# A change to a kernel

A Trainium2 kernel in raw Bass. Each change is traced through the code before it is run; then its result is given, and at the end why.

## The inputs

From the reference program:

~~~python
kernel_name = 'mk_prb_d1_jaxref_r2_779b83'
~~~

The reference program's inputs, by name, type and shape:

~~~text
L0_attn_x: float32 [8, 1024, 512]
L0_attn_ln_w: float32 [512]
L0_attn_ln_b: float32 [512]
L0_attn_in_proj_w: float32 [2320, 512]
L0_attn_conv_w: float32 [1280, 4]
L0_attn_conv_b: float32 [1280]
L0_attn_A_log: float32 [16]
L0_attn_D: float32 [16]
L0_attn_dt_bias: float32 [16]
L0_attn_gamma: float32 [1024]
L0_attn_out_proj_w: float32 [512, 1024]
L0_ffn_w_qr: float32 [4, 512]
L0_ffn_w_kvr: float32 [4, 512]
L0_ffn_w_q: float32 [4, 512, 512]
L0_ffn_w_kv: float32 [4, 1024, 512]
L0_ffn_w_out: float32 [4, 512, 512]
L0_ffn_null_kv: float32 [2, 4, 8, 1, 64]
L0_ffn_null_token: float32 [1, 1, 512]
~~~

## The kernel

This version passes the check below. Parts that the changes do not touch are left out, as marked.

~~~python
from contextlib import ExitStack
import concourse.bass as bass
from concourse import mybir
from concourse.alu_op_type import AluOpType as ALU
ACT = mybir.ActivationFunctionType
AX = mybir.AxisListType
F32 = mybir.dt.float32
F16 = mybir.dt.float16
I32 = mybir.dt.int32
P = 128
NB, L, D = 8, 1024, 512
T = NB * L
KD = D // P
DI, NS, NH, HD = 1024, 128, 16, 64
# ... lines 15 to 19 left out
CK = BLK // P
NBLK = T // BLK
NCH = NBLK * CK
# ... lines 23 to 31 left out
WS = 64.0
# ... lines 33 to 41 left out
CW = (WC + NH) // NC5
NSM = 2 * G + NH
# ... lines 44 to 48 left out
    def wait_ge(self, sem, n):
        if self.seen.get(sem.name, 0) < n:
            self.eng.wait_ge(sem, n)
            self.seen[sem.name] = n
class Tally:
    def __init__(self, sem):
        self.sem, self.n = sem, 0
    def up(self):
        self.n += 1
        return self.sem, 1
    def now(self):
        return self.sem, self.n
# ... lines 61 to 87 left out
def make_plan():
# ... lines 89 to 97 left out
    def front(i):
# ... lines 99 to 108 left out
        for ct in range(NCT):
            yield ("conv", i, ct)
            yield 2.6
            if ct == 1:
                yield ("cum", i)
# ... lines 114 to 120 left out
    def back(i):
        for c in range(CK):
# ... lines 123 to 131 left out
            yield ("inter", ch)
# ... lines 133 to 139 left out
            yield ("intra", ch)
            yield 3.4
            yield ("root", ch)
# ... lines 143 to 148 left out
    plan.append(("bias",))
# ... lines 150 to 154 left out
    plan.append(("proj_a", NCH - 1))
    plan.append(("proj_b", NCH - 1))
    plan.append(("mamba_done",))
# ... lines 158 to 255 left out
    plan.append(("attention",))
# ... lines 257 to 288 left out
class Sems:
    def __init__(self, sem):
        def two(name):
            return [sem(f"{name}{j}") for j in range(2)]
        self.const = sem("const_in")
        self.small, self.stage = sem("small_in"), two("stage_in")
        self.id16 = self.a_exp = self.zb = sem("prep_act")
        self.half = self.scales = self.lnb = self.ones = sem("prep_dve")
        self.whi_m, self.wlo_m = sem("w_high"), sem("w_low")
        self.wb_mm, self.wb, self.rb_mm, self.rb = sem("wbias_mm"), sem("wbias"), sem("rbias_mm"), sem("rbias")
        self.x_in, self.var, self.r1, self.v2, self.r2, self.q2 = (
            sem(s) for s in ("x_in", "var", "rsd1", "var2", "rsd2", "q2"))
        self.xn, self.hi, self.xh, self.sum, self.xl = (sem(s) for s in ("xn", "row_hi", "xh", "skip_sum", "xl"))
        self.turned, self.xT, self.skip_out, self.row_out = (sem(s) for s in ("x_turned", "xT", "skip_out", "row_out"))
        self.lg_mm, self.lg, self.sct, self.score = (sem(s) for s in ("lg_mm", "lg", "score_tanh", "score"))
        self.ex0, self.ex1, self.da, self.halo0 = (sem(s) for s in ("ex_arg", "ex", "dt_a", "halo_zero"))
        self.conv_mm, self.raw, self.halo, self.cv0, self.conv = (
            sem(s) for s in ("conv_mm", "raw", "halo", "tap0", "conv"))
# ... lines 307 to 314 stand in the diff
        self.inter_mm, self.yi, self.yd, self.st_mm, self.new, self.m = (
            sem(s) for s in ("inter_mm", "y_inter", "y_skip", "state_mm", "state", "mask"))
        self.w_mm, self.y2, self.yz, self.sq, self.ms, self.rt = (
            sem(s) for s in ("intra_mm", "y_intra", "y_gated", "square", "mean_sq", "root"))
        self.yh, self.yl, self.yt_mm, self.yT, self.o_mm, self.o = (
            sem(s) for s in ("y_high", "y_low", "y_turned", "yT", "o_mm", "o"))
        self.sk_in, self.acc_out = two("skip_in"), two("skip_acc_out")
        self.dve, self.act = sem("dve_own"), sem("act_own")
        self.pool_set, self.zero_out, self.kb_id = (sem(s) for s in ("pool_set", "zero_out", "kb_id"))
        self.wst, self.wsc, self.wlo = two("wst_in"), sem("w_scaled"), sem("w_lo")
        self.null_kv, self.nv = two("null_in"), sem("nulls")
        self.topk_mm, self.topk, self.rank_out, self.cnt = (sem(s) for s in ("topk_mm", "topk", "rank_out", "cnt"))
        self.rbc, self.slot, self.gat = two("rank_in"), sem("slot"), [sem(f"gat_in{j}") for j in range(RT)]
        self.gt_mm, self.qs, self.xr = sem("rows_turned"), sem("row_score"), sem("rowsT")
# ... lines 329 to 339 left out
def program(nc, x, w_in, ln_w, ln_b, conv_w, conv_b, a_log, d_skip, dt_bias, gamma, w_out,
            w_route, wq, wkv, wo, null_k, null_v, null_tok, consts, out):
    ctx = ExitStack()
    with ctx:
        S = Sems(lambda name: ctx.enter_context(nc.semaphore(name)))
# ... lines 345 to 350 left out
        cum_d = scratch("cum", (NBLK, NH, BLK), F32)
# ... lines 352 to 355 left out
        def sb(stack, name, shape, dt):
            return stack.enter_context(nc.sbuf_tensor(name, shape, dt))
        def sb2(stack, name, shape, dt, n=2):
            return [sb(stack, f"{name}{i}", shape, dt) for i in range(n)]
# ... lines 360 to 365 left out
        mam = ExitStack()
        with mam:
# ... lines 368 to 375 left out
            dt_b = sb(mam, "dt_b", [P, NH], F32)
            a_neg = sb(mam, "a_neg", [P, NH], F32)
            d_bc = sb(mam, "d_bc", [P, NH], F32)
# ... lines 379 to 385 left out
            xhT = sb2(mam, "xhT", [P, 2, KD, BLK], F16)
            stats = sb(mam, "stats", [P, CK, 6], F32)
            mv = sb(mam, "mv", [P, CK, 2], F32)
            nrm = sb(mam, "nrm", [P, 6, CK], F32)
            prep = ExitStack()
            with prep:
                lw = sb(prep, "lw", [P, KD], F32)
                lb = sb(prep, "lb", [P, KD], F32)
                gm = sb(prep, "gm", [P, KI], F32)
                lb_bc = sb(prep, "lb_bc", [P, KD, P], F32)
                bias_bc = sb(prep, "bias_bc", [P, WC + NH], F32)
                al = sb(prep, "al", [P, NH], F32)
                w_routes = sb(prep, "w_routes", [P, KD, 2 * G], F32)
                wout_f = sb(prep, "wout_f", [P, KI, D], F32)
                stage = sb2(prep, "stage", [P, KD, CW], F32)
                lw64 = sb(prep, "lw64", [P, KD], F32)
# ... lines 402 to 408 stand in the diff
            halo = sb(mam, "halo", [P, NCT, TAPS - 1], F32)
            cv = sb2(mam, "cv", [P, BLK], F32)
            xsT = sb2(mam, "xsT", [P, NCT, BLK], F32)
            bc = sb(mam, "bc", [P, NH, P], F32)
            de = sb(mam, "de", [P, NH, P], F32)
            skipb = sb2(mam, "skipb", [P, D], F32)
            xdt = sb(mam, "xdt", [P, NH, HD], F32)
            dxs = sb(mam, "dxs", [P, NH, HD], F32)
            xw = sb(mam, "xw", [P, NH, HD], F32)
            state = sb2(mam, "state", [P, NH, HD], F32)
            btok = sb(mam, "btok", [P, P], F32)
            gmask = sb(mam, "gmask", [P, P], F32)
            decs = sb(mam, "decs", [P, 3, NH], F32)
            zs = sb(mam, "zs", [P, DI], F32)
            yb = sb(mam, "yb", [P, NH, HD], F32)
# ... lines 424 to 427 left out
        wst = sb2(ctx, "wst", [P, KD, SC], F32)
        rbc = sb2(ctx, "rbc", [P, L], F16)
        rjunk = sb(ctx, "rjunk", [P, L], F16)
        slot_f = sb(ctx, "slot_f", [P, RT], F32)
        slot_i = sb2(ctx, "slot_i", [P, RT], I32)
        gat = sb2(ctx, "gat", [P, ROW], F32, RT)
        kb = sb2(ctx, "kb", [P, H, NK], F16)
        vhi = sb2(ctx, "vhi", [P, KT, H, DH + 1], F16)
        nkf = sb2(ctx, "nkf", [DH, H], F32)
        nkl = sb2(ctx, "nkl", [DH, 2, H], F16)
        nvf = sb2(ctx, "nvf", [H, DH + 1], F32)
        nvd = sb(ctx, "nvd", [H, H, DH + 1], F32)
        nvb = sb2(ctx, "nvb", [96, H, DH + 1], F16)
        pnm = sb(ctx, "pnm", [P, QT, 104], F16)
        res = sb2(ctx, "res", [P, D], F32)
# ... lines 443 to 454 left out
        qscore = sb2(ctx, "qscore", [P, QT], F32)
        xq = sb(ctx, "xq", [P, 2 * KD, NQ], F16)
        xk = sb(ctx, "xk", [P, 2 * KD, NK], F16)
        qa = sb2(ctx, "qa", [P, H, NQ], F16)
        qb = sb(ctx, "qb", [P, H, NQ], F16)
        ka = sb2(ctx, "ka", [P, H, KW], F16)
        vlo = sb2(ctx, "vlo", [P, KT, H, DH], F16)
# ... lines 462 to 465 left out
        pf = sb2(ctx, "pf", [P, KT, NQ], F32)
        ph = sb2(ctx, "ph", [P, 2, KT, NQ], F16, LAG + 1)
        rden = sb(ctx, "rden", [P, H, QT], F32)
        of = sb2(ctx, "of", [P, QT, DH], F32)
        ohl = sb(ctx, "ohl", [P, 2, QT, D], F16)
        oT = sb2(ctx, "oT", [P, 2 * KD, P], F16)
        accb = sb2(ctx, "accb", [P, D], F32)
# ... lines 473 to 477 left out
        psum = {
            "stage": lambda n: [("single", S.wb, n + 1)],
            "bias": lambda: [("single", S.rb, c + 1) for c in range(NCT)],
# ... lines 481 to 483 left out
            "cum": lambda i: [("single", S.cum, i + 1), ("single", S.cumT, i + 1)],
# ... lines 485 to 487 left out
            "last_turn": lambda: [("pair", S.yT, NCH)],
            "inter": lambda ch: [("pair", S.yi, ch + 1)],
            "state": lambda ch: [("pair", S.new, ch + 1)],
            "proj_a": lambda ch: [("single", S.o, ch + 1)],
            "intra": lambda ch: [("pair", S.y2, ch + 1)],
# ... lines 493 to 515 left out
        def bank(*step, n=0):
            return seats[step][n][0]
        def given_back(*step, n=0):
            return seats[step][n][1] or (S.const, 16)
        pe, ve, ac, po, sp = nc.tensor, nc.vector, nc.scalar, nc.gpsimd, nc.sync
# ... lines 521 to 526 left out
        def tensor_engine():
# ... lines 528 to 539 left out
            def bias():
                q.wait_ge(S.wb, NC5)
                for c in range(NCT):
                    q.wait_ge(*given_back("bias", n=c))
                    pe.transpose(bank("bias", n=c)[:, 0:P], bias_bc[:, DI + c * P:DI + (c + 1) * P], id32).then_inc(S.rb_mm, 1)
# ... lines 545 to 576 left out
            def cum(i):
                xr = dts[:, 0, :].rearrange("p (c h) -> p c h", c=CK)
                q.wait_ge(S.da, i + 1)
                q.wait_ge(*given_back("cum", i))
                bk = bank("cum", i)
                for c in range(CK):
                    ins = pe.matmul(bk[:, c * NH:(c + 1) * NH], upper, xr[:, c, :], start=True, stop=True)
                ins.then_inc(S.cum_mm, 1)
                q.wait_ge(*given_back("cum", i, n=1))
                bk = bank("cum", i, n=1)
                for c in range(CK):
                    ins = pe.matmul(bk[0:NH, c * P:(c + 1) * P], xr[:, c, :], upper, start=True, stop=True)
                ins.then_inc(S.cumT_mm, 1)
            def open_(ch):
                i, c = divmod(ch, CK)
# ... lines 592 to 594 left out
                px = bank("open", ch)
                for k in range(KI):
                    ins = pe.transpose(px[:, k * P:(k + 1) * P], xs[:, k, cs], id32)
                ins.then_inc(S.px, 1)
# ... lines 599 to 602 left out
            def z(ch, j):
                i, c = divmod(ch, CK)
# ... lines 605 to 623 left out
            def last_turn():
                turn_y(NCH - 1, "last_turn")
            def inter(ch):
                i, c = divmod(ch, CK)
                cs, xs = slice(c * P, (c + 1) * P), xsT[i % 2]
                b, first = divmod(ch, TPS)
                if first:
                    q.wait_ge(S.new, ch)
                else:
                    q.wait_ge(S.st0, b + 1)
                q.wait_ge(*given_back("inter", ch))
                pi, sf = bank("inter", ch), state[ch % 2][:].rearrange("p h d -> p (h d)")
# ... lines 636 to 646 left out
            def proj(ch, half):
                bk = bank("proj_a", ch)
                for k in range(half * KI // 2, (half + 1) * KI // 2):
# ... lines 650 to 659 left out
            def intra(ch):
                q.wait_ge(S.m, ch + 1)
                q.wait_ge(S.xdt, ch + 1)
                q.wait_ge(*given_back("intra", ch))
                pw = bank("intra", ch)
                for h in range(NH):
                    ins = pe.matmul(pw[:, h * HD:(h + 1) * HD], de[:, h, :], xdt[:, h, :], start=True, stop=True)
                ins.then_inc(S.w_mm, 1)
            def mamba_done():
                q.wait_ge(S.o, NCH)
            def attention():
# ... lines 671 to 731 left out
            def max_(n, k):
                u = n % 2
                qt, h2 = divmod(k, H // 2)
# ... lines 735 to 789 left out
            def outs(n, qt, half):
                wh, wl = wts[n // NB % 2]
                bk, o_ = bank("out_a", n, qt), oT[qt % 2]
                for k in range(half * KD // 2, (half + 1) * KD // 2):
# ... lines 794 to 803 left out
            does = {"prep": prep, "stage": stage_, "bias": bias, "weights_ready": weights_ready, "turn": turn,
                    "logits": logits, "conv": conv, "cum": cum, "open": open_, "z": z, "gate": gate,
                    "last_turn": last_turn, "inter": inter, "state": state_, "proj_a": proj_a, "proj_b": proj_b,
                    "intra": intra, "mamba_done": mamba_done, "attention": attention, "rank_in": rank_in,
# ... lines 808 to 813 left out
        def vector_engine():
            q = Queue(ve)
            own = Tally(S.dve)
            ve.memset(neghalf[:], -0.5).then_inc(S.half, 1)
            q.wait_ge(S.const, 16)
            def prep():
# ... lines 820 to 826 left out
                ve.tensor_copy(lb_bc[:], lb[:].unsqueeze(2).to_broadcast([P, KD, P])).then_inc(S.lnb, 1)
                q.wait_ge(S.lnb, 3)
                q.wait_ge(S.whi_m, 1)
                ve.scalar_tensor_tensor(slo[:, :, 0:2 * G], w_routes[:], WS, shi[:, :, 0:2 * G], ALU.mult, ALU.subtract)
                for k in range(KI):
                    q.wait_ge(S.whi_m, k + 2)
                    ve.scalar_tensor_tensor(olo[:, k, :], wout_f[:, k, :], gm64[:, k:k + 1], ohi[:, k, :],
                                            ALU.mult, ALU.subtract)
            def stage_(n):
# ... lines 836 to 839 left out
                for k in range(KD):
                    q.wait_ge(S.whi_m, 1 + KI + KD * n + (2 * k + 2 if last else k + 1))
                    ins = ve.scalar_tensor_tensor(wlo[:, k, n * CW:n * CW + w], s[:, k, 0:w], lw64[:, k:k + 1],
                                                  whi[:, k, n * CW:n * CW + w], ALU.mult, ALU.subtract)
                    if last:
                        ins = ve.scalar_tensor_tensor(slo[:, k, 2 * G:], s[:, k, w:CW], lw64[:, k:k + 1],
                                                      shi[:, k, 2 * G:], ALU.mult, ALU.subtract)
                ins.then_inc(S.wlo_m, 1)
            def bias():
# ... lines 849 to 852 left out
                ve.scalar_tensor_tensor(z_bias[0:1, :], bias_bc[32:33, 0:DI], WS, z_bias[32:33, :], ALU.mult, ALU.subtract)
                ve.tensor_tensor(dt_b[:], dt_b[:], bias_bc[:, WC:], ALU.add)
                for c in range(NCT):
                    q.wait_ge(S.rb_mm, c + 1)
                    ve.tensor_copy(raw_bias[:, c:c + 1], bank("bias", n=c)[:, 0:1]).then_inc(S.rb, 1)
# ... lines 858 to 861 left out
            def stat0(i):
# ... lines 863 to 869 left out
                ve.tensor_scalar(t0, var, EPS, None, ALU.add).then_inc(S.var, 1)
            def stat1(i):
# ... lines 872 to 876 left out
                ve.tensor_scalar(v2, v2, EPS, None, ALU.add).then_inc(S.v2, 1)
# ... lines 878 to 880 left out
            def norm(i, c):
# ... lines 882 to 885 left out
                ve.tensor_scalar(xn[:], xin[:, c, :], mean[:, c:c + 1], r1[:, c:c + 1], ALU.subtract, ALU.mult).then_inc(S.xn, 1)
            def low(i, c):
                q.wait_ge(S.xh, CK * i + c + 1)
                ve.scalar_tensor_tensor(xh[:, 1, :], xn[:], r2[:, c:c + 1], xh[:, 0, :], ALU.mult, ALU.subtract).then_inc(S.xl, 1)
            xr, ex, sq, s2, pl = (dts[:, j, :].rearrange("p (c h) -> p c h", c=CK) for j in range(5))
            def logits(i):
                b, half = divmod(i, 2)
                q.wait_ge(S.lg_mm, i + 1)
                sm = bank("logits", i)[:, 0:CK * NSM].rearrange("p (c n) -> p c n", c=CK)
                for c in range(CK):
                    ve.tensor_scalar(logit[:, half * CK + c, b, :], sm[:, c, 0:2 * G], q2[:, c:c + 1], 1.0 / WS, ALU.mult, ALU.mult)
                ve.scalar_tensor_tensor(xr, sm[:, :, 2 * G:], 1.0 / WS, dt_b[:].unsqueeze(1).to_broadcast([P, CK, NH]),
                                        ALU.mult, ALU.add).then_inc(S.lg, 1)
                q.wait_ge(S.lg, i + 1)
            def dt(i):
                half = i % 2
                sc = rowt[:, :, D:ROW]
                q.wait_ge(S.sct, i + 1)
                ve.tensor_scalar(sc, sc, 0.5, 0.5, ALU.mult, ALU.add).then_inc(S.score, 1)
                ve.scalar_tensor_tensor(ex, xr, -1.0, xr, ALU.mult, ALU.max).then_inc(S.ex0, 1)
                q.wait_ge(S.ex1, i + 1)
                ve.tensor_scalar(sq, ex, 2.0, None, ALU.add).then_inc(*own.up())
# ... lines 908 to 915 left out
                for j in range(15, 1, -2):
                    q.wait_ge(*own.now())
                    ve.scalar_tensor_tensor(pl, pl, 2.0 / j, s2, ALU.add, ALU.mult).then_inc(*own.up())
                q.wait_ge(*own.now())
                ve.scalar_tensor_tensor(pl, pl, 2.0, sq, ALU.add, ALU.mult).then_inc(*own.up())
                q.wait_ge(*own.now())
                d_ = dt_t[i % 2]
                ve.scalar_tensor_tensor(d_[:], xr, 0.0, pl, ALU.max, ALU.add).then_inc(*own.up())
                q.wait_ge(*own.now())
                ve.tensor_tensor(xr, d_[:], a_neg[:].unsqueeze(1).to_broadcast([P, CK, NH]), ALU.mult).then_inc(S.da, 1)
                if half == 0:
                    q.wait_ge(S.halo, NCT * i)
                    ve.memset(halo[:], 0.0).then_inc(S.halo0, 1)
            def silu(i, ct):
                t, x_ = NCT * i + ct, xsT[i % 2]
                q.wait_ge(S.th, t + 1)
                ve.scalar_tensor_tensor(x_[:, ct, :], x_[:, ct, :], 1.0, cv[ct % 2][:], ALU.add, ALU.mult).then_inc(S.xs, 1)
            def conv(i, ct):
                r_, c_ = raw[ct % 2], cv[ct % 2]
                q.wait_ge(S.cv0, NCT * i + ct + 1)
                for t in range(1, TAPS - 1):
                    ve.scalar_tensor_tensor(c_[:], r_[:, t:t + BLK], taps[:, ct, t:t + 1], c_[:], ALU.mult, ALU.add).then_inc(*own.up())
                    q.wait_ge(*own.now())
                t = TAPS - 1
                ve.scalar_tensor_tensor(c_[:], r_[:, t:t + BLK], taps[:, ct, t:t + 1], c_[:], ALU.mult, ALU.add).then_inc(S.conv, 1)
                if ct:
# ... lines 942 to 949 stand in the diff
                if ch % TPS == 0:
                    q.wait_ge(S.inter_mm, ch)
                    q.wait_ge(S.sd, ch)
                    ve.memset(state[ch % 2][:], 0.0).then_inc(S.st0, 1)
# ... lines 954 to 960 stand in the diff
                ve.tensor_tensor(xdt[:], p3, dt_t[u][:, c, :].unsqueeze(2).to_broadcast([P, NH, HD]), ALU.mult).then_inc(S.xdt, 1)
                q.wait_ge(S.yd, ch)
                ve.tensor_tensor(dxs[:], p3, d_bc[:].unsqueeze(2).to_broadcast([P, NH, HD]), ALU.mult).then_inc(S.dxs, 1)
                q.wait_ge(S.g, ch + 1)
                q.wait_ge(S.btok, ch + 1)
                ve.tensor_tensor(gmask[:], bank("open", ch, n=1)[:, P:2 * P], upper, ALU.mult).then_inc(S.gm, 1)
            def sz(ch, j):
                zj = zs[:, j * 512:(j + 1) * 512]
                q.wait_ge(S.zt, 2 * ch + j + 1)
                ve.scalar_tensor_tensor(zj, zj, 1.0, bank("z", ch, j)[:], ALU.add, ALU.mult).then_inc(S.zs, 1)
            def split_low(ch):
                q.wait_ge(S.yh, ch + 1)
                ve.scalar_tensor_tensor(yhl[:, 1, :], yb[:].rearrange("p h d -> p (h d)"), yn[:, 2:3], yhl[:, 0, :],
                                        ALU.mult, ALU.subtract).then_inc(S.yl, 1)
# ... lines 975 to 978 left out
                    split_low(ch - 1)
            def gate(ch):
                sz(ch, 1)
            def inter(ch):
                i, c = divmod(ch, CK)
                q.wait_ge(S.inter_mm, ch + 1)
                q.wait_ge(S.ec, i + 1)
                q.wait_ge(S.yl, ch)
                ve.tensor_tensor(yb[:], bank("inter", ch)[:].rearrange("p (h d) -> p h d", h=NH),
                                 ecum[i % 2][:, c, :].unsqueeze(2).to_broadcast([P, NH, HD]), ALU.mult).then_inc(S.yi, 1)
            def state_(ch):
                new = state[(ch + 1) % 2]
                q.wait_ge(S.st_mm, ch + 1)
                q.wait_ge(S.sd, ch + 1)
# ... lines 993 to 999 stand in the diff
                q.wait_ge(S.sk_in[ch % 2], 16 * (ch // 2 + 1))
                ve.scalar_tensor_tensor(sk[:], bank("proj_a", ch)[:], 1.0 / WS, sk[:], ALU.mult, ALU.add).then_inc(S.o, 1)
            def intra(ch):
                yf = yb[:].rearrange("p h d -> p (h d)")
                q.wait_ge(S.w_mm, ch + 1)
                q.wait_ge(S.yd, ch + 1)
                ve.tensor_tensor(yb[:], yb[:], bank("intra", ch)[:].rearrange("p (h d) -> p h d", h=NH), ALU.add).then_inc(S.y2, 1)
                q.wait_ge(S.y2, ch + 1)
                q.wait_ge(S.zs, 2 * ch + 2)
                ve.scalar_tensor_tensor(yf, yf, 0.5 / WS, zs[:], ALU.mult, ALU.mult).then_inc(S.yz, 1)
            def root(ch):
                q.wait_ge(S.sq, ch + 1)
                ve.tensor_scalar(yn[:, 1:2], yn[:, 0:1], 1.0 / DI, EPS, ALU.mult, ALU.add).then_inc(S.ms, 1)
            def last_turn():
                split_low(NCH - 1)
            def mamba_done():
                q.wait_ge(S.o, NCH)
            def attention():
                q.wait_ge(S.pool_set, 1)
                q.wait_ge(S.kb_id, 2)
            def nulls(g):
# ... lines 1021 to 1026 left out
                ve.tensor_tensor(nl[:, 1, :], nk[:], nl[:, 0, :], ALU.subtract)
                ve.tensor_tensor(nvd[:], nv[:].unsqueeze(1).to_broadcast([H, H, DH + 1]),
                                 cst[0:H, C_ID:C_ID + H].unsqueeze(2).to_broadcast([H, H, DH + 1]), ALU.mult).then_inc(*own.up())
# ... lines 1030 to 1033 left out
                ve.tensor_tensor(nb[64:64 + H], nvd[:], nb[0:H], ALU.subtract).then_inc(S.nv, 1)
# ... lines 1035 to 1043 left out
            def bit(n):
# ... lines 1045 to 1049 left out
                ve.tensor_scalar(junk[:], lg[:], cand.bitcast(F32), 0.0, ALU.is_ge, ALU.add, accum_out=num[:, 1:2]).then_inc(*own.up())
# ... lines 1051 to 1054 left out
            def ranks():
                val = found.bitcast(F32)
                q.wait_ge(*own.now())
                ve.tensor_scalar(gt[:], lg[:], val, 0.0, ALU.is_gt, ALU.add, accum_out=num[:, 1:2])
                ve.tensor_scalar(eq[:], lg[:], val, None, ALU.is_equal).then_inc(*own.up())
                q.wait_ge(*own.now())
                ve.tensor_tensor(num[:, 2:3], ks, num[:, 1:2], ALU.subtract)
                ve.tensor_tensor_scan(rk[:], eq[:], zero[:], 0.0, ALU.add, ALU.add).then_inc(*own.up())
# ... lines 1063 to 1065 left out
                ve.tensor_tensor(gt[:], gt[:], eq[:], ALU.add).then_inc(*own.up())
                q.wait_ge(*own.now())
                ve.tensor_tensor_scan(rk[:], gt[:], zero[:], 0.0, ALU.add, ALU.add).then_inc(*own.up())
                q.wait_ge(*own.now())
                ve.tensor_copy(rk16[:], rk[:]).then_inc(S.topk, 1)
            def slots():
                ve.scalar_tensor_tensor(eq[:], rk[:], cst[0:NR, C_BASE:C_BASE + 1], gt[:], ALU.add, ALU.mult).then_inc(S.topk, 1)
# ... lines 1073 to 1078 left out
                ve.tensor_reduce(cnt[:], selt[:].rearrange("p c (b j) -> p c b j", b=NB)[:, :, :, 0:G], AX.X, ALU.add).then_inc(*own.up())
# ... lines 1080 to 1083 left out
                ve.tensor_tensor(idx0, idx0, none[:], ALU.add).then_inc(*own.up())
# ... lines 1085 to 1091 left out
            def rank(n, kind):
                q.wait_ge(S.rbc[kind], 16 * (n + 1))
                for j in range(KT if kind else QT):
                    ve.tensor_scalar(rjunk[:], rbc[kind][:], cst[:, C_J + j:C_J + j + 1], 0.0, ALU.is_le, ALU.add,
                                     accum_out=slot_f[:, kind * QT + j:kind * QT + j + 1]).then_inc(*own.up())
                    q.wait_ge(*own.now())
                if kind:
                    for j in range(RT):
                        q.wait_ge(S.gat[j], 16 * (n - 1))
                    ve.tensor_scalar(slot_i[n % 2][:], slot_f[:], float(n % NB * L), None, ALU.add).then_inc(S.slot, 1)
# ... lines 1102 to 1110 left out
            def low_queries(n, e):
                qa_, bk = qa[n % 2], bank("q", n, e)
                q.wait_ge(S.qa, KD * n + e + 1)
                for a in range(2):
                    ins = ve.scalar_tensor_tensor(qa_[DH:P, 2 * e + a, :], bk[a * DH:(a + 1) * DH, :], 1.0 / WS,
                                                  qa_[0:DH, 2 * e + a, :], ALU.mult, ALU.subtract)
                ins.then_inc(S.qlo, 1)
            def low_keys(n, e2):
# ... lines 1119 to 1121 left out
                for a in range(2):
                    src = bk[a * DH:(a + 1) * DH, :].rearrange("p (e t) -> p e t", e=2)
                    hs = slice(4 * e2 + a, 4 * e2 + a + 3, 2)
                    ins = ve.scalar_tensor_tensor(kb_[0:DH, hs, :], src, 1.0 / WS, ka_[0:DH, hs, 0:NK], ALU.mult, ALU.subtract)
# ... lines 1126 to 1142 left out
            def vlow(n, j):
# ... lines 1144 to 1147 left out
                ve.scalar_tensor_tensor(vlo[u][:, j, :, :], src, kscore[:, j:j + 1], vhi[u][:, j, :, 0:DH],
                                        ALU.mult, ALU.subtract).then_inc(S.vlo, 1)
            def max_(n, k):
                qt, h2 = divmod(k, H // 2)
# ... lines 1152 to 1159 left out
            def shift(n):
# ... lines 1161 to 1163 left out
                ve.scalar_tensor_tensor(pnl[:], shift_, MS, snl[:], ALU.mult, ALU.add).then_inc(S.pn0, 1)
# ... lines 1165 to 1168 left out
                ve.tensor_tensor(pnm[:, :, 32:32 + H], pnl[:], pnm[:, :, 0:H], ALU.subtract).then_inc(S.pnm, 1)
# ... lines 1170 to 1176 left out
            def score(n, h):
                p_, f = ph[h % (LAG + 1)], pf[h % 2]
                q.wait_ge(S.ph, H * n + h + 1)
                ve.tensor_tensor(p_[:, 1, 0], f[:, 0], p_[:, 0, 0], ALU.subtract).then_inc(S.plv, 1)
            def value(n, h):
# ... lines 1182 to 1189 left out
                ve.tensor_tensor(of[h % 2][:], o3[:, :, 0:DH], rden[:, h, :].unsqueeze(2).to_broadcast([P, QT, DH]),
                                 ALU.mult).then_inc(S.of, 1)
            def add_up(b, c, total):
                q.wait_ge(*own.now())
                ve.scalar_tensor_tensor(accb[c % 2][:], total, cnt[:, c, b:b + 1], accb[c % 2][:], ALU.mult,
                                        ALU.add).then_inc(S.tot[c % 2], 1)
            def merge(b, c):
                s, k = gres[c % 2], TPS // 2 * b + c // 2
                q.wait_ge(S.gres[c % 2], 16 * (HELD_FILLS + G * (k + 1)))
                ve.tensor_tensor(s[0], s[0], s[1], ALU.add)
                ve.tensor_tensor(s[2], s[2], s[3], ALU.add).then_inc(*own.up())
                q.wait_ge(*own.now())
                ve.tensor_tensor(s[0], s[0], s[2], ALU.add).then_inc(*own.up())
                q.wait_ge(S.acc_in[c % 2], 16 * (k + 1))
                add_up(b, c, s[0])
            def held_(c):
                s = gres[c % 2]
                q.wait_ge(S.gres[c % 2], 16 * (G - 1) * (c // 2 + 1))
                ve.tensor_tensor(held[c], s[0], s[1], ALU.add).then_inc(*own.up())
                q.wait_ge(*own.now())
                ve.tensor_tensor(held[c], held[c], s[2], ALU.add).then_inc(S.held, 1)
            def last_rows():
                b = NB - 1
                for c in range(TPS):
                    q.wait_ge(S.gres[c // G], 16 * (HELD_FILLS + G * (TPS // 2 * b + 1)))
                    ve.tensor_tensor(held[c], held[c], gres[c // G][c % G], ALU.add).then_inc(*own.up())
                    q.wait_ge(S.acc_in[c % 2], 16 * (TPS // 2 * b + c // 2 + 1))
                    add_up(b, c, held[c])
            does = {"prep": prep, "stage": stage_, "bias": bias, "weights_ready": weights_ready, "stat0": stat0,
                    "stat1": stat1, "stat2": stat2, "norm": norm, "low": low, "logits": logits, "dt": dt,
                    "silu": silu, "conv": conv, "cum": cum, "open": open_, "z": z, "gate": gate, "inter": inter,
                    "state": state_, "proj_b": proj_b, "intra": intra, "root": root, "last_turn": last_turn,
                    "mamba_done": mamba_done, "attention": attention, "nulls": nulls, "rank_in": rank_in, "bit": bit,
# ... lines 1223 to 1228 left out
        def scalar_engine():
# ... lines 1230 to 1233 left out
            def prep():
                q.wait_ge(S.small, 16 * 10)
                ac.activation(a_neg[:], al[:], ACT.Exp).then_inc(S.a_exp, 1)
                q.wait_ge(S.scales, 2)
                ac.mul(shi[:, :, 0:2 * G], w_routes[:], WS).then_inc(S.whi_m, 1)
                for k in range(KI):
                    ac.activation(ohi[:, k, :], wout_f[:, k, :], ACT.Copy, scale=gm64[:, k:k + 1]).then_inc(S.whi_m, 1)
            def stage_(n):
# ... lines 1242 to 1246 left out
                for k in range(KD):
                    ac.activation(whi[:, k, n * CW:n * CW + w], s[:, k, 0:w], ACT.Copy, scale=lw64[:, k:k + 1]).then_inc(S.whi_m, 1)
                    if n == NC5 - 1:
                        ac.activation(shi[:, k, 2 * G:], s[:, k, w:CW], ACT.Copy, scale=lw64[:, k:k + 1]).then_inc(S.whi_m, 1)
            def bias():
# ... lines 1252 to 1258 left out
            def norm(i, c):
# ... lines 1260 to 1265 left out
                ac.activation(xh[:, 0, :], xn[:], ACT.Copy, scale=r2[:, c:c + 1]).then_inc(S.xh, 1)
# ... lines 1267 to 1272 left out
            def dt(i):
                b, half = divmod(i, 2)
                q.wait_ge(S.lg, i + 1)
                ac.activation(rowt[:, :, D:ROW], logit[:, half * CK:(half + 1) * CK, b, :], ACT.Tanh, scale=0.5).then_inc(S.sct, 1)
                ex = dts[:, 1, :].rearrange("p (c h) -> p c h", c=CK)
                q.wait_ge(S.ex0, i + 1)
                ac.activation(ex, ex, ACT.Exp, scale=-1.0).then_inc(S.ex1, 1)
# ... lines 1280 to 1283 left out
            def conv(i, ct):
                t, r_, c_ = NCT * i + ct, raw[ct % 2], cv[ct % 2]
                q.wait_ge(S.conv_mm, t + 1)
                q.wait_ge(S.conv, t - 1)
                ac.activation(r_[:, TAPS - 1:], bank("conv", i, ct)[:], ACT.Identity, bias=raw_bias[:, ct:ct + 1],
                              scale=1.0 / WS).then_inc(S.raw, 1)
                if i % 2 == 0 and ct == 0:
                    q.wait_ge(S.halo0, i // 2 + 1)
                ac.copy(r_[:, 0:TAPS - 1], halo[:, ct, :]).then_inc(*own.up())
                q.wait_ge(S.raw, t + 1)
                q.wait_ge(*own.now())
                ac.copy(halo[:, ct, :], r_[:, BLK:]).then_inc(S.halo, 1)
                q.wait_ge(S.xs, t - 1)
                ac.activation(c_[:], r_[:, 0:BLK], ACT.Identity, bias=conv_bias[:, ct:ct + 1], scale=taps[:, ct, 0:1]).then_inc(S.cv0, 1)
                if ct:
                    silu(i, ct - 1)
# ... lines 1300 to 1306 stand in the diff
            def open_(ch):
                q.wait_ge(S.d1, ch + 1)
                q.wait_ge(S.bc, 16 * (ch + 1))
                ac.activation(decs[:, 1, :], decs[:, 0, :], ACT.Exp)
                ac.activation(decs[:, 2, :], bc[:, :, P - 1], ACT.Exp).then_inc(S.cd, 1)
                q.wait_ge(S.g, ch + 1)
                q.wait_ge(S.st_mm, ch)
                ac.copy(btok[:], bank("open", ch, n=1)[:, 0:P]).then_inc(S.btok, 1)
            yf = yb[:].rearrange("p h d -> p (h d)")
# ... lines 1316 to 1321 stand in the diff
                q.wait_ge(S.z_mm, 2 * ch + j + 1)
# ... lines 1323 to 1340 stand in the diff
                ac.activation(yhl[:, 0, :], yf, ACT.Square, accum_out=yn[:, 0:1]).then_inc(S.sq, 1)
            def last_turn():
                split_high(NCH - 1)
                turn_y(NCH - 1, "last_turn")
            def mamba_done():
                q.wait_ge(S.o, NCH)
            def attention():
                for i in range(2):
                    ac.mul(kb[i][DH:DH + H, :, :], cst[0:H, C_ID:C_ID + H].unsqueeze(2).to_broadcast([H, H, NK]), MS).then_inc(S.kb_id, 1)
                q.wait_ge(S.pool_set, 1)
            def weight(g, k):
                n, s = NSP * g + k, wst[k % 2]
                wh = wts[g % 2][0]
                q.wait_ge(S.wst[k % 2], 16 * (n // 2 + 1))
# ... lines 1355 to 1382 left out
            def vs(n, j):
# ... lines 1384 to 1386 left out
                ac.activation(vhi[n % 2][:, j, :, 0:DH], bank("v", n, j)[:].rearrange("p (h d) -> p h d", h=H), ACT.Copy,
                              scale=kscore[:, j:j + 1]).then_inc(S.vh, 1)
            def shift(n):
                q.wait_ge(S.pn0, n + 1)
                ac.activation(pnl[:], pnl[:], ACT.Exp, scale=SCALE).then_inc(S.pn1, 1)
            def score(n, h):
# ... lines 1393 to 1397 left out
                ac.activation(f[:].rearrange("p k q -> p (k q)"), bank("score", n, h)[:], ACT.Exp, scale=SCALE).then_inc(S.pf, 1)
# ... lines 1399 to 1416 left out
            does = {"prep": prep, "stage": stage_, "bias": bias, "weights_ready": weights_ready, "norm": norm,
                    "turn": turn, "dt": dt, "silu": silu, "conv": conv, "cum": cum, "open": open_, "z": z,
                    "gate": gate, "intra": intra, "last_turn": last_turn, "mamba_done": mamba_done,
                    "attention": attention, "weight": weight, "ranks_done": ranks_done, "row": row, "q": qs,
# ... lines 1421 to 1424 left out
        def pool_engine():
            q = Queue(po)
            q.wait_ge(S.const, 16)
            q.wait_ge(S.half, 1)
            r1, r2, _, t0, v2 = (nrm[:, j, :] for j in range(5))
            row16 = rowt[:].bitcast(F16)
            def weights_ready():
                q.wait_ge(S.rb, NCT)
            def stat0(i):
                q.wait_ge(S.var, i + 1)
                po.tensor_tensor(r1, t0, neghalf[:], ALU.pow).then_inc(S.r1, 1)
            def stat1(i):
                q.wait_ge(S.v2, i + 1)
                po.tensor_tensor(r2, v2, neghalf[:], ALU.pow).then_inc(S.r2, 1)
            def norm(i, c):
# ... lines 1440 to 1454 stand in the diff
                q.wait_ge(S.st_mm, ch)
                po.tensor_tensor(xw[:], xdt[:], decs[:, 1, :].unsqueeze(2).to_broadcast([P, NH, HD]), ALU.mult).then_inc(S.xw, 1)
                b, first = divmod(ch, TPS)
                if first:
                    q.wait_ge(S.new, ch)
                else:
                    q.wait_ge(S.st0, b + 1)
                q.wait_ge(S.inter_mm, ch)
                po.tensor_tensor(new[:], old[:], decs[:, 2, :].unsqueeze(2).to_broadcast([P, NH, HD]), ALU.mult).then_inc(S.sd, 1)
            def inter(ch):
# ... lines 1465 to 1473 stand in the diff
            def mamba_done():
                q.wait_ge(S.o, NCH)
            def attention():
                po.memset(pnm[:], 0.0)
                for i in range(2):
                    po.memset(nvb[i][:], 0.0)
                    po.memset(vhi[i][:], 1.0)
                    po.memset(nvf[i][:], 1.0)
                po.memset(res[0][:], 0.0).then_inc(S.pool_set, 1)
                q.wait_ge(S.pool_set, 1)
                q.wait_ge(S.kb_id, 2)
            def weight(g, k):
                wh, wl = wts[g % 2]
                cs = slice(k * SC, (k + 1) * SC)
                q.wait_ge(S.wsc, NSP * g + k + 1)
                q.wait_ge(S.out_mm, QT * NB * (g - 1))
                po.tensor_tensor(wl[:, :, cs], wst[k % 2][:], wh[:, :, cs], ALU.subtract).then_inc(S.wlo, 1)
            def ranks_done():
                q.wait_ge(S.cnt, 1)
            def gather(n, j):
# ... lines 1494 to 1496 left out
                po.indirect_dma_start(gat[j][:], None, rows_d,
                                      bass.IndirectOffsetOnAxis(ap=slot_i[n % 2][:, j:j + 1], axis=0)).then_inc(S.gat[j], 16)
            def score(n, h):
                f, p_ = pf[h % 2], ph[h % (LAG + 1)]
                q.wait_ge(S.ph, H * n + h + 1)
                po.tensor_tensor(p_[:, 1, 1], f[:, 1], p_[:, 0, 1], ALU.subtract).then_inc(S.plp, 1)
            def value(n, h):
                hs = slice(h * DH, (h + 1) * DH)
                q.wait_ge(S.oh, H * n + h + 1)
                po.tensor_tensor(ohl[:, 1, :, hs], of[h % 2][:], ohl[:, 0, :, hs], ALU.subtract).then_inc(S.olo, 1)
            def gather_results(dst, sem, b, c, g, ready, stored):
# ... lines 1508 to 1510 left out
                po.indirect_dma_start(dst, None, res_d[b][0:RES0 + ready * NQ, :], bass.IndirectOffsetOnAxis(
                    ap=idx_tok[:, c, b * 2 * G + g:b * 2 * G + g + 1], axis=0)).then_inc(sem, 16)
            def fetch(b, c, g):
                if c < 2 and b == 0:
                    q.wait_ge(S.held, TPS)
                q.wait_ge(S.tot[c % 2], TPS // 2 * b + c // 2)
                gather_results(gres[c % 2][g], S.gres[c % 2], b, c, g, G, NB * (G - 1) + b + 1)
            def fetch_held(c, g):
                q.wait_ge(S.held, c - 1)
                gather_results(gres[c % 2][g], S.gres[c % 2], NB - 1, c, g, G - 1, NB * (G - 1))
            def last_rows():
                b = NB - 1
                for j in range(2):
                    q.wait_ge(S.tot[j], TPS // 2 * b)
# ... lines 1525 to 1531 stand in the diff
                if step[0] in does:
                    does[step[0]](*step[1:])
        def sync_engine():
            q = Queue(sp)
            sp.dma_start(cst[:], consts).then_inc(S.const, 16)
            def prep():
                for dst, src in ((lw[:], ln_w.rearrange("(k p) -> p k", p=P)),
                                 (lb[:], ln_b.rearrange("(k p) -> p k", p=P)),
                                 (gm[:], gamma.rearrange("(k p) -> p k", p=P)),
                                 (al[:], a_log.partition_broadcast(P)),
                                 (d_bc[:], d_skip.partition_broadcast(P)),
                                 (dt_b[:], dt_bias.partition_broadcast(P)),
                                 (taps[:], conv_w.rearrange("(c p) t -> p c t", p=P)),
                                 (conv_bias[:], conv_b.rearrange("(c p) -> p c", p=P)),
# ... lines 1546 to 1554 left out
                q.wait_ge(S.rb, NCT)
            def stat0(i):
                q.wait_ge(S.skip_out, 16 * i)
                sp.dma_start(xin[:], x[i * BLK:(i + 1) * BLK, :].rearrange("(c p) d -> p c d", p=P)).then_inc(S.x_in, 16)
            def turn(i, c):
                if c == CK - 1:
                    q.wait_ge(S.sum, CK * (i + 1))
                    sp.dma_start(skip_d[i * BLK:(i + 1) * BLK, :].rearrange("(c p) d -> p c d", p=P), xin[:]).then_inc(S.skip_out, 16)
            def dt(i):
                q.wait_ge(S.score, i + 1)
                q.wait_ge(S.sum, CK * (i + 1))
                sp.dma_start(rows_d[i * BLK:(i + 1) * BLK, :].rearrange("(c p) d -> p c d", p=P), rowt[:]).then_inc(S.row_out, 16)
            def cum(i):
                q.wait_ge(S.cumT, i + 1)
# ... lines 1569 to 1575 stand in the diff
                sp.dma_start(bc[:], cum_d[i][:, c * P:(c + 1) * P].partition_broadcast(P)).then_inc(S.bc, 16)
            def load_skip(ch):
                q.wait_ge(S.acc_out[ch % 2], 16 * (ch // 2))
                q.wait_ge(S.skip_out, 16 * (ch // CK + 1))
                sp.dma_start(skipb[ch % 2][:], skip_d[ch * P:(ch + 1) * P, :]).then_inc(S.sk_in[ch % 2], 16)
            def open_(ch):
                if ch == 0:
                    load_decay(0)
                    load_skip(0)
                if ch + 1 < NCH:
                    load_decay(ch + 1)
            def proj_b(ch):
                q.wait_ge(S.o, ch + 1)
                sp.dma_start(acc_d[ch * P:(ch + 1) * P, :], skipb[ch % 2][:]).then_inc(S.acc_out[ch % 2], 16)
            def skip(ch):
                if ch + 1 < NCH:
                    load_skip(ch + 1)
            def mamba_done():
                q.wait_ge(S.o, NCH)
                q.wait_ge(S.row_out, 16 * NBLK)
                q.wait_ge(S.skip_out, 16 * NBLK)
                for j in range(2):
                    q.wait_ge(S.acc_out[j], 16 * NCH // 2)
            def attention():
# ... lines 1600 to 1621 left out
            def rank_load(n, kind):
                g, b = divmod(n, NB)
                q.wait_ge(S.slot, n)
                sp.dma_start(rbc[kind][:], rank_d[b * 2 * G + kind * G + g].partition_broadcast(P)).then_inc(S.rbc[kind], 16)
            def out_b(n, qt):
                g, b = divmod(n, NB)
# ... lines 1628 to 1646 left out
            does = {"prep": prep, "stage": stage_, "weights_ready": weights_ready, "stat0": stat0, "turn": turn,
                    "dt": dt, "cum": cum, "open": open_, "proj_b": proj_b, "skip": skip, "mamba_done": mamba_done,
                    "attention": attention, "weight": weight, "nulls": nulls, "ranks": ranks, "ranks_done": ranks_done,
# ... lines 1650 to 1659 left out
def kernel(L0_attn_x, L0_attn_ln_w, L0_attn_ln_b, L0_attn_in_proj_w, L0_attn_conv_w, L0_attn_conv_b,
# ... lines 1661 to 1670 left out
    for r in range(NR):
        b, j = divmod(r, 2 * G)
# ... lines 1673 to 1706 left out
~~~

## The check

Each version is built for the chip and then run in the instruction-level simulator with its race detector on. The run must end, and the outputs must be finite and agree with the reference within bounds. A version can fail by a data race, a semaphore race, a deadlock, NaN or inf, wrong values, a read of memory that it has not written, or a refusal by the build. The simulator fills memory that was never written with NaN and refuses most reads of bytes that still belong to an earlier tile. The race detector takes semaphore waits and drains, with what follows from them, as order. Queue order serves between TensorE's matmuls and transposes, except in the row-tile case below; on another engine it does not order a compute instruction's write after an earlier compute instruction's read, whatever the distance. It also counts as data races, when nothing orders them, two engines on one PSUM bank and 32-partition quadrant, reads included; two matmuls from different row tiles of one tiling mode into one bank and quadrant; and two Pool instructions in which different Q7 cores both read or both write the same 16 partitions, the cores being counted from each operand's start partition. A wait on an engine's compute instruction covers its earlier compute instructions. Most reads of SBUF or PSUM bytes last written under another tensor's name are refused, padding included.

## Change 1, to the kernel above

~~~diff
--- before.py
+++ after.py
@@ -307,8 +307,8 @@
         self.th, self.xs = sem("silu_tanh"), sem("xs")
         self.cum_mm, self.cum, self.ec, self.cumT_mm, self.cumT, self.cum_out = (
             sem(s) for s in ("cum_mm", "cum", "ecum", "cumT_mm", "cumT", "cum_out"))
-        self.bc, self.st0, self.px, self.g, self.diff, self.d1, self.cd = (
-            sem(s) for s in ("bc_in", "state_zero", "xs_turned", "gram", "diff", "dec_arg", "dec"))
+        self.bc, self.st0, self.px, self.g, self.d1, self.cd = (
+            sem(s) for s in ("bc_in", "state_zero", "xs_turned", "gram", "dec_arg", "dec"))
         self.btok, self.xdt, self.dxs, self.gm, self.xw, self.sd = (
             sem(s) for s in ("btok", "xdt", "dxs", "gmask", "xw", "state_decayed"))
         self.z_mm, self.zt, self.zs, self.e = (sem(s) for s in ("z_mm", "z_tanh", "z_silu", "decay"))
@@ -402,7 +402,7 @@
                 gm64 = sb(prep, "gm64", [P, KI], F32)
             dts = sb(mam, "dts", [P, 5, CK * NH], F32)
             dt_t = sb2(mam, "dt", [P, CK, NH], F32)
-            cum_t = sb2(mam, "cum", [P, CK, NH], F32)
+            ncum = sb2(mam, "ncum", [P, CK, NH], F32)
             ecum = sb2(mam, "ecum", [P, CK, NH], F32)
             cumT = sb(mam, "cumT", [NH, BLK], F32)
             raw = sb2(mam, "raw", [P, BLK + TAPS - 1], F32)
@@ -942,8 +942,9 @@
                     silu(i, ct - 1)
             def cum(i):
                 q.wait_ge(S.cum_mm, i + 1)
-                q.wait_ge(S.diff, CK * (i - 1))
-                ve.tensor_copy(cum_t[i % 2][:], bank("cum", i)[:, 0:CK * NH].rearrange("p (c h) -> p c h", c=CK)).then_inc(S.cum, 1)
+                q.wait_ge(S.e, CK * (i - 1))
+                ve.tensor_scalar(ncum[i % 2][:], bank("cum", i)[:, 0:CK * NH].rearrange("p (c h) -> p c h", c=CK), -1.0, None,
+                                 ALU.mult).then_inc(S.cum, 1)
             def open_(ch):
                 i, c = divmod(ch, CK)
                 u = i % 2
@@ -954,7 +955,7 @@
                 q.wait_ge(S.bc, 16 * (ch + 1))
                 q.wait_ge(S.cum, i + 1)
                 q.wait_ge(S.sd, ch)
-                ve.tensor_tensor(decs[:, 0, :], bc[:, :, P - 1], cum_t[u][:, c, :], ALU.subtract).then_inc(S.d1, 1)
+                ve.tensor_tensor(decs[:, 0, :], bc[:, :, P - 1], ncum[u][:, c, :], ALU.add).then_inc(S.d1, 1)
                 q.wait_ge(S.px, ch + 1)
                 q.wait_ge(S.w_mm, ch)
                 p3 = bank("open", ch)[:].rearrange("p (h d) -> p h d", h=NH)
@@ -993,7 +994,8 @@
                 ve.tensor_tensor(new[:], new[:], bank("state", ch)[:].rearrange("p (h d) -> p h d", h=NH), ALU.add).then_inc(S.new, 1)
                 q.wait_ge(S.e, ch + 1)
                 q.wait_ge(S.gm, ch + 1)
-                ve.tensor_tensor(de[:], de[:], gmask[:].unsqueeze(1).to_broadcast([P, NH, P]), ALU.mult).then_inc(S.m, 1)
+                ve.scalar_tensor_tensor(de[:], de[:], 1.0, gmask[:].unsqueeze(1).to_broadcast([P, NH, P]), ALU.min,
+                                        ALU.mult).then_inc(S.m, 1)
             def proj_b(ch):
                 sk = skipb[ch % 2]
                 q.wait_ge(S.o_mm, ch + 1)
@@ -1300,7 +1302,7 @@
             def cum(i):
                 q.wait_ge(S.cum, i + 1)
                 q.wait_ge(S.yi, CK * (i - 1))
-                ac.activation(ecum[i % 2][:], cum_t[i % 2][:], ACT.Exp).then_inc(S.ec, 1)
+                ac.activation(ecum[i % 2][:], ncum[i % 2][:], ACT.Exp, scale=-1.0).then_inc(S.ec, 1)
                 q.wait_ge(S.cumT_mm, i + 1)
                 q.wait_ge(S.cum_out, 16 * i)
                 ac.copy(cumT[:], bank("cum", i, n=1)[0:NH, :]).then_inc(S.cumT, 1)
@@ -1316,6 +1318,15 @@
             def split_high(ch):
                 q.wait_ge(S.rt, ch + 1)
                 ac.activation(yhl[:, 0, :], yf, ACT.Copy, scale=yn[:, 2:3]).then_inc(S.yh, 1)
+            def decays(ch, half):
+                i, c = divmod(ch, CK)
+                q.wait_ge(S.bc, 16 * (ch + 1))
+                q.wait_ge(S.cum, i + 1)
+                q.wait_ge(S.w_mm, ch)
+                for h in range(half * NH // 2, (half + 1) * NH // 2):
+                    ins = ac.activation(de[:, h, :], bc[:, h, :], ACT.Exp, bias=ncum[i % 2][:, c, h:h + 1])
+                if half:
+                    ins.then_inc(S.e, 1)
             def z(ch, j):
                 if j == 0 and ch:
                     split_high(ch - 1)
@@ -1323,18 +1334,15 @@
                 q.wait_ge(S.yz, ch)
                 ac.activation(zs[:, j * 512:(j + 1) * 512], bank("z", ch, j)[:], ACT.Tanh, scale=0.5 / WS).then_inc(S.zt, 1)
                 if j == 0:
-                    q.wait_ge(S.diff, ch + 1)
-                    ac.activation(de[:], de[:], ACT.Relu).then_inc(*own.up())
+                    decays(ch, 0)
             def turn_y(ch, *step):
                 q.wait_ge(S.yt_mm, ch + 1)
                 q.wait_ge(S.o_mm, ch)
                 ac.copy(yT[:].bitcast(F32).rearrange("p j t -> p (j t)"), bank(*step)[:]).then_inc(S.yT, 1)
             def gate(ch):
-                relu = own.now()
                 if ch:
                     turn_y(ch - 1, "gate", ch)
-                q.wait_ge(*relu)
-                ac.activation(de[:], de[:], ACT.Exp, scale=-1.0).then_inc(S.e, 1)
+                decays(ch, 1)
             def intra(ch):
                 q.wait_ge(S.yz, ch + 1)
                 q.wait_ge(S.yt_mm, ch)
@@ -1440,15 +1448,7 @@
                 q.wait_ge(S.hi, CK * i + c + 1)
                 po.tensor_tensor(row16[:, c, D:2 * D], xn[:], row16[:, c, 0:D], ALU.subtract)
                 po.tensor_tensor(xin[:, c, :], xin[:, c, :], xn[:], ALU.add).then_inc(S.sum, 1)
-            def differences(ch):
-                i, c = divmod(ch, CK)
-                q.wait_ge(S.bc, 16 * (ch + 1))
-                q.wait_ge(S.cum, i + 1)
-                q.wait_ge(S.w_mm, ch)
-                po.tensor_tensor(de[:], cum_t[i % 2][:, c, :].unsqueeze(2).to_broadcast([P, NH, P]), bc[:], ALU.subtract).then_inc(S.diff, 1)
             def open_(ch):
-                if ch == 0:
-                    differences(0)
                 old, new = state[ch % 2], state[(ch + 1) % 2]
                 q.wait_ge(S.xdt, ch + 1)
                 q.wait_ge(S.cd, ch + 1)
@@ -1465,9 +1465,6 @@
                 q.wait_ge(S.yi, ch + 1)
                 q.wait_ge(S.dxs, ch + 1)
                 po.tensor_tensor(yb[:], yb[:], dxs[:], ALU.add).then_inc(S.yd, 1)
-            def intra(ch):
-                if ch + 1 < NCH:
-                    differences(ch + 1)
             def root(ch):
                 q.wait_ge(S.ms, ch + 1)
                 po.tensor_tensor(yn[:, 2:3], yn[:, 1:2], neghalf[:, 0:1], ALU.pow).then_inc(S.rt, 1)
@@ -1525,7 +1522,7 @@
                 for c in range(TPS):
                     gather_results(gres[c // G][c % G], S.gres[c // G], b, c, G - 1, G, ITEMS)
             does = {"weights_ready": weights_ready, "stat0": stat0, "stat1": stat1, "norm": norm, "open": open_,
-                    "inter": inter, "intra": intra, "root": root, "mamba_done": mamba_done, "attention": attention,
+                    "inter": inter, "root": root, "mamba_done": mamba_done, "attention": attention,
                     "weight": weight, "ranks_done": ranks_done, "gather": gather, "score": score, "value": value,
                     "fetch": fetch, "fetch_held": fetch_held, "last_rows": last_rows}
             for step in plan:
@@ -1569,7 +1566,7 @@
                 sp.dma_start(cum_d[i], cumT[:]).then_inc(S.cum_out, 16)
             def load_decay(ch):
                 i, c = divmod(ch, CK)
-                q.wait_ge(S.diff, ch)
+                q.wait_ge(S.e, ch)
                 q.wait_ge(S.d1, ch)
                 q.wait_ge(S.cd, ch)
                 q.wait_ge(S.cum_out, 16 * (i + 1))
~~~

### Trace

1. The hunks in order.
- Sems: `S.diff` is removed.
- Allocation: `cum_t` becomes `ncum`, same shape [P, CK, NH] fp32, two buffers.
- Vector `cum`: waits on `S.e` in place of `S.diff`; writes `ncum = -cum` from the "cum" bank.
- Vector `open_`: `decs[:, 0, :] = bc + ncum` replaces `bc - cum_t`.
- Vector `state_`: `de = min(de, 1.0) * gmask`.
- Scalar `cum`: `ecum = exp(-ncum)`.
- Scalar `decays(ch, half)` is new: eight Exp activations per half, reading `bc` and `ncum`, writing `de`; `S.e` rises after half 1.
- Scalar `z` and `gate`: Relu and the whole-tile Exp give way to `decays(ch, 0)` and `decays(ch, 1)`.
- Pool: `differences`, its call in `open_`, `intra` and its `does` entry go.
- Sync `load_decay`: waits `S.e >= ch` in place of `S.diff >= ch`.

2. Values. With token p on the partition and token t on the free axis, the old chain gave exp(-relu(cum_p - cum_t)) = min(1, exp(cum_t - cum_p)). The new chain gives exp(bc[h, t] + ncum[p, h]) = exp(cum_t - cum_p), then the min with 1.0. The results agree. `decs[:, 0, :]` and `ecum` keep their values by two sign changes.

3. Does the unclamped Exp overflow? `cum` is a running sum of `dt * a_neg` over the 128 tokens of a chunk (`upper` matmul per `c`). If `a_neg` is negative as named (the sign line is left out), `cum` falls along the chunk, so for t < p the argument is positive. fp32 exp overflows above about 88.7, so a mean |dt·a| above about 0.7 per token in one head puts inf into `de`. The input values are not printed, so this stays possible and not certain. The inf would not last: min(inf, 1.0) is 1.0, applied before the multiply by `gmask`, so no inf·0 arises. TensorE reads `de` only after `q.wait_ge(S.m, ch + 1)`, so the outputs stay finite.

4. Legality. The bias `ncum[i % 2][:, c, h:h + 1]` is a [128, 1] fp32 SBUF pointer operand, which the Trainium skill, "ScalarE: Activation LUTs", lists as allowed for bias. Both SBUF inputs of the new `scalar_tensor_tensor` start at partition 0. The `tensor_scalar` has one PSUM input and writes SBUF. No buffer grows.

5. First writers. `ncum` is written by vector `cum(i)`; its readers (vector `open_`, scalar `cum`, `decays`) all wait `S.cum >= i + 1`. `de` is written for heads 0 to 7 in `z(ch, 0)` and 8 to 15 in `gate(ch)`. `S.e` rides on head 15, and a wait on an engine's compute instruction covers its earlier compute instructions, so vector's `q.wait_ge(S.e, ch + 1)` follows all sixteen writes. `S.e` still rises once per chunk, from one engine.

6. Is `de` overwritten too early? `decays(ch)` waits `S.w_mm >= ch`, the `intra(ch - 1)` matmuls that read `de`. Those followed `S.m >= ch`, vector's in-place mask, so both earlier users are done. At ch = 0 no user exists.

7. Is `ncum[i % 2]` overwritten too early? Block i reuses the buffer of block i - 2, whose chunks end at index CK(i - 1) - 1. `S.e >= CK * (i - 1)` covers `decays` of that last chunk. Scalar `open_(ch)` waits `S.d1 >= ch + 1` and, in the order of the plan (open, z, gate), stands before `gate(ch)`, so vector's own read in `open_` is covered through `S.e`; scalar `cum(i - 2)` is an earlier scalar instruction as well. The cover is wider than `S.diff` gave.

8. Is `bc` overwritten too early? `bc` is a single buffer. `load_decay(ch)` waits `S.e >= ch`, `S.d1 >= ch`, `S.cd >= ch`: all three readers of chunk ch - 1. For ch = 1 the DMA starts after `gate(0)` on scalar; for ch = 63 after `gate(62)`. `S.bc` reaches 16(ch + 1) with one DMA in flight, since the next load needs `S.d1 >= ch + 1`.

9. Can the later `S.e` close a cycle? Sync `open_(ch)` calls `load_decay(ch + 1)` and now blocks until scalar finishes `gate(ch)`. What that needs:
- `z(ch, 0)`: `S.rt >= ch`, `S.z_mm`, `S.yz >= ch`; all from chunk ch - 1 or TensorE's `z`.
- `decays`: `S.bc >= 16(ch + 1)`, issued in sync `open_(ch - 1)`, earlier; `S.w_mm >= ch` from `intra(ch - 1)`.
- `turn_y(ch - 1)`: `S.yt_mm >= ch` and `S.o_mm >= ch - 1`, the projection of chunk ch - 2.
The old code already blocked here on `S.d1` and `S.cd >= ch + 1`; the added span is open to gate. A cycle needs a sync step planned between `open` ch and `gate` ch on which a compute step in that span depends. The plan interleaves `front` steps there, and those lines are left out. Of the printed dependencies, `S.x_in` from sync `stat0` is the candidate: if `("stat0", i)` lies in that span, vector `stat0` would wait for a load queued behind the blocked sync, and with ch > 0 `S.yt_mm` needs vector's `split_low(ch - 1)`. Whether it falls there, before `split_low`, is not printed. Scalar `cum` waits `S.cum_out >= 16 * i`, a store issued a block earlier. `proj_b` on vector waits for `S.sk_in`, but the ending `last_turn`, `proj_a`, `proj_b` puts the projection of ch - 1 after the turn done in `gate(ch)`. The printed lines show no cycle.

10. Vector's new wait `S.e >= CK * (i - 1)` in `cum(i)`: that count comes from the last gate of block i - 2. The neighbouring scalar `cum(i)` waits `S.yi >= CK * (i - 1)`, raised in vector `inter` of the same chunk, later than its `gate`; so the plan places `cum(i)` after that gate, and the wait can be met.

11. Waits removed with `differences`: pool's `S.bc`, `S.cum`, `S.w_mm`. Pool `open_` keeps `S.xdt >= ch + 1`, which follows vector's waits on `S.bc`, `S.cum` and `S.w_mm >= ch`. Scalar formerly inherited the three through `S.diff` and now holds them directly. The dropped `own` wait in `gate` ordered Relu before Exp only; the writes of `zs` and `yT` next to `decays` touch other buffers.

12. Weighing. No race and no wrong value follows from the printed lines. Two risks stay open: inf in `de` between Exp and the min, which depends on unprinted inputs and matters if intermediate values are held to be finite, and a sync cycle through an interleaved front step in the unprinted plan. Neither is certain; the first is the likelier, as a 128-token decay sum above 88 is plausible, though the min removes it before any matmul. The riskiest new access is the scalar read of the single `bc`, closed by `q.wait_ge(S.e, ch)` in `load_decay`. A pass is forecast, narrowly.

Verdict before the run: it passes the check (chance of passing: 52 in 100).

### Result

The version produced NaN or inf.

~~~text
NonfiniteError: dt.float32@bc_set+768:[[2048, 128], [1, 128]]_acted has 6146 nonfinite elements, 37.51220703125%
~~~

## Trying a fix

Step 3 found it: `bc_set+768`, with rows of 2048 = NH * P, reads as head 6 of `bc` in `decays(ch, 0)`; 6146 of its 128 x 128 Exp results are nonfinite. Step 12's min comes too late. The argument needs a bound before Exp.

~~~diff
--- before.py
+++ after.py
@@ -959,4 +959,6 @@
                 q.wait_ge(S.px, ch + 1)
                 q.wait_ge(S.w_mm, ch)
+                ve.scalar_tensor_tensor(de[:], ncum[u][:, c, :].unsqueeze(2).to_broadcast([P, NH, P]), -1.0, bc[:],
+                                        ALU.mult, ALU.min)
                 p3 = bank("open", ch)[:].rearrange("p (h d) -> p h d", h=NH)
                 ve.tensor_tensor(xdt[:], p3, dt_t[u][:, c, :].unsqueeze(2).to_broadcast([P, NH, HD]), ALU.mult).then_inc(S.xdt, 1)
@@ -1323,7 +1325,7 @@
                 q.wait_ge(S.bc, 16 * (ch + 1))
                 q.wait_ge(S.cum, i + 1)
-                q.wait_ge(S.w_mm, ch)
+                q.wait_ge(S.xdt, ch + 1)
                 for h in range(half * NH // 2, (half + 1) * NH // 2):
-                    ins = ac.activation(de[:, h, :], bc[:, h, :], ACT.Exp, bias=ncum[i % 2][:, c, h:h + 1])
+                    ins = ac.activation(de[:, h, :], de[:, h, :], ACT.Exp, bias=ncum[i % 2][:, c, h:h + 1])
                 if half:
                     ins.then_inc(S.e, 1)
~~~

Exp now sees min(bc, cum) - cum, never above 0, so no overflow. Vector writes `de` after `S.w_mm >= ch`; `S.xdt` follows that write and releases Scalar, and `S.e` carries the new reads of `bc` and `ncum` to their overwriters. No buffer or semaphore is added. The new Scalar wait on `S.xdt` rests only on Vector's `open_`, planned earlier. The left-out plan and a second hidden fault remain the risk. Chance of passing: 86 in 100.

The patched version passed the check.

The run confirms that bounding the argument before Exp cures the fault; the patched version was not run on a chip. Both halves of `decays` now wait for an extra Vector pass over the whole of `de`, after the change had taken such a pass off Pool. The `ALU.min` with 1.0 in `state_` is left with almost nothing to clamp and could probably go; that was not run. That `open_` is "planned earlier" rests on left-out lines of the plan; the run ended, so the wait was met.

## Why change 1 failed

The deciding rule comes from the message: the activation's own result (`_acted`) is refused when nonfinite, before Vector's `ALU.min` with 1.0 reaches that result. The original kernel was protected by `ACT.Relu` before Exp.

On a chip the min would likely turn the overflowed values into 1.0 before the `gmask` multiply, and TensorE reads `de` only after `S.m`, so likely only the checker objects; not run.

The trace in hindsight. Step 3 found the place and let it go: "The inf would not last: min(inf, 1.0) is 1.0". It assumed that only values reaching the outputs count, though the check lists NaN or inf as a failure of its own. Step 12 then noted that the risk "matters if intermediate values are held to be finite" and called a sum above 88 "plausible", yet forecast a pass.

The printed lines could not settle whether Exp overflows, since the inputs are not printed. Step 2 is right about the values after the min; what it passed over is that the removed Relu had also kept Exp's argument at or below zero.

The sync cycle of step 9 did not appear: the patched version keeps `q.wait_ge(S.e, ch)` in `load_decay` and passes.

To carry over. When a change moves a clamp from before an Exp to after it, bound the argument over the masked-out half as well: a decay difference across a 128-token chunk passes 88.7 at about 0.7 per token, and the check refuses the inf at the activation itself.
